# A change to a kernel

A Trainium2 kernel in raw Bass. Each change is traced through the code before it is run; then its result is given, and at the end why.

## The inputs

From the reference program:

~~~python
kernel_name = 'mk_macaron_d2_jaxref_r8_14e3b7'
~~~

The reference program's inputs, by name, type and shape:

~~~text
L0_attn_hidden_states: float32 [4, 512, 128]
L0_attn_attention_mask: float32 [4, 128]
L0_attn_rel_embeddings: float32 [64, 128]
L0_attn_Wq: float32 [128, 128]
L0_attn_bq: float32 [128]
L0_attn_Wk: float32 [128, 128]
L0_attn_bk: float32 [128]
L0_attn_Wv: float32 [128, 128]
L0_attn_bv: float32 [128]
L0_attn_Wo: float32 [128, 128]
L0_attn_bo: float32 [128]
L0_attn_ln_scale: float32 [128]
L0_attn_ln_bias: float32 [128]
L0_ffn_switch_w: float32 [128, 8]
L0_ffn_switch_b: float32 [8]
L0_ffn_w1: float32 [8, 128, 512]
L0_ffn_b1: float32 [8, 512]
L0_ffn_w2: float32 [8, 512, 128]
L0_ffn_b2: float32 [8, 128]
L1_attn_Wk: float32 [128, 128]
L1_attn_bk: float32 [128]
L1_attn_Wq: float32 [128, 128]
L1_attn_bq: float32 [128]
L1_attn_Wv: float32 [128, 128]
L1_attn_bv: float32 [128]
L1_attn_Wp: float32 [128, 128]
L1_attn_bp: float32 [128]
L1_ffn_signatures_raw: float32 [64, 128]
L1_ffn_knot_values: float32 [8]
L1_ffn_temperature: float32 [1]
L1_ffn_compress_w1: float32 [128, 32]
L1_ffn_compress_b1: float32 [32]
L1_ffn_compress_w2: float32 [32, 2]
L1_ffn_compress_b2: float32 [2]
L1_ffn_spline_w1: float32 [64, 2, 16]
L1_ffn_spline_b1: float32 [64, 16]
L1_ffn_spline_w2: float32 [64, 16, 1]
L1_ffn_spline_b2: float32 [64, 1]
L1_ffn_directions: float32 [64, 128]
L1_ffn_norm_gamma: float32 [128]
L1_ffn_norm_beta: float32 [128]
L1_ffn_output_scale: float32 [1]
~~~

## The kernel

This version passes the check below. Parts that the changes do not touch are left out, as marked.

~~~python
from contextlib import ExitStack, contextmanager
import numpy as np
import concourse.bass as bass
from concourse import mybir
F32 = mybir.dt.float32
BF16 = mybir.dt.bfloat16
I32 = mybir.dt.int32
ALU = mybir.AluOpType
ACT = mybir.ActivationFunctionType
AX = mybir.AxisListType
P = 128
B, S, D = 4, 512, 128
# ... lines 13 to 37 left out
HEADS, DH = 16, 8
# ... lines 39 to 41 left out
GROUP = 4
GROUPS = HEADS // GROUP
T4 = S // P
# ... lines 45 to 73 left out
TABLE_ROWS = HEADS * NP_
# ... lines 75 to 82 left out
assert CHUNK * TABLE_CHUNKS == TABLE_ROWS and CHUNK % HEADS == 0 and CHUNK <= P
BATCH_CHUNKS = 2 * (TABLE_CHUNKS + 1)
# ... lines 85 to 110 left out
ROWS_CHUNK = CHUNK // HEADS
# ... lines 112 to 118 left out
def row_address(b, row):
    return b * TAB_SPAN + MARGIN + row // ROWS_CHUNK * CHUNK_SPAN + row % ROWS_CHUNK * HEADS * S
# ... lines 121 to 127 left out
def host_tables():
# ... lines 129 to 134 left out
    return {
        "own_head": (p[:, None] // DH == np.arange(HEADS)).astype(np.float32),
# ... lines 137 to 141 left out
def attention_dram(nc):
    def dram(n, shape, dt=F32):
        return nc.dram_tensor(n, shape, dt).ap()
    return {
        "stack": [dram(f"stacked_{n}", (MARGIN + B * HEADS * 32 * FAR_PITCH,)) for n in "qk"],
# ... lines 147 to 149 left out
def keep_busy(pe, bank, ident, x, count):
    for _ in range(count):
        pe.matmul(bank, ident[:, :], x[:, 0:4, :].rearrange("p t d -> p (t d)"), start=True, stop=True)
# ... lines 153 to 161 left out
def constants_phase(nc, ctx, x, x_dram, xs_dram, switch):
    def sb(n, shape, dt=F32):
        return ctx.enter_context(nc.sbuf_tensor(f"c_{n}", shape, dt))
    c = {
        "ident": sb("ident", [P, P]),
# ... lines 167 to 188 left out
    with nc.Block() as block:
# ... lines 190 to 201 left out
        def _(dve):
            dve.memset(c["ident"][:, :], 1.0).then_inc(filled, 1)
# ... lines 204 to 210 left out
        def _(pool):
# ... lines 212 to 214 left out
            pool.affine_select(c["ident"][:, :], c["ident"][:, :], compare_op=ALU.is_equal, fill=0.0,
# ... lines 216 to 239 left out
def ffn_phase(nc, kept, name, x, arrivals, consts, w, scratch_dram, aside=None, late=None, closing=None):
    c = consts
    xs_dram, ys_dram = scratch_dram
    with ExitStack() as ctx:
# ... lines 244 to 246 left out
        def ps(n, shape, dt=F32):
            return ctx.enter_context(nc.psum_tensor(f"{name}_{n}", shape, dt))
# ... lines 249 to 262 left out
        xnT = sb("xnT", [P, TILES, P])
# ... lines 264 to 287 left out
        before = sb("before", [P, EXPERTS, EXPERTS])
# ... lines 289 to 306 left out
        if closing:
            closing.prepare(sb, ps, sem, psT, late.ps)
# ... lines 309 to 320 left out
        pos_ready, blanks_ready, rows_ready = sem("pos_ready"), sem("blanks_ready"), sem("rows_ready")
# ... lines 322 to 344 left out
        with nc.Block() as block:
            @block.sync
            def _(sp):
# ... lines 348 to 361 left out
                if late:
                    late.load(sp)
                sp.wait_ge(weights_in, FFN_LOADS * 16)
                sp.wait_ge(b1_ready, 1)
                sp.wait_ge(rows_ready, 1)
# ... lines 367 to 420 left out
            def _(act):
# ... lines 422 to 427 left out
                def copy_xnT(g):
                    act.wait_ge(xnT_psum, g + 1)
                    nc.scalar.copy(xnT[:, 4 * g:4 * g + 4, :], psT[:, g % 2, :, :]).then_inc(xnT_ready, 1)
# ... lines 431 to 489 left out
                act.wait_ge(rows_ready, 1)
# ... lines 491 to 509 left out
            def _(dve):
# ... lines 511 to 642 left out
                dve.scalar_tensor_tensor(packed_i[:, :], slot_row[:, 1, :], float(EXPERTS), owner[:, 1, :], ALU.mult, ALU.add)\
                    .then_inc(rows_ready, 1)
# ... lines 645 to 659 left out
                dve.wait_ge(rows_ready, 1)
# ... lines 661 to 676 left out
                if late:
                    late.shape(dve)
# ... lines 679 to 683 left out
            def _(pe):
                def turn_set(g):
                    for k in range(4):
                        t = 4 * g + k
                        pe.wait_ge(xn_ready, t + 1)
                        last = pe.transpose(psT[:, g % 2, k, :], xn[:, t, 0:D], c["ident"][:, :])
                    last.then_inc(xnT_psum, 1)
                def score(g):
                    pe.wait_ge(xnT_ready, g + 1)
                    for k in range(4):
                        last = pe.matmul(ps_logits(g)[:, k, :], xnT[:, 4 * g + k, :], switch_w[:, :], start=True, stop=True)
# ... lines 695 to 707 left out
                if closing:
                    closing.turn(pe, 0)
                    closing.turn(pe, 1)
                    closing.project(pe, 0)
                    closing.turn(pe, 2)
                    closing.project(pe, 1)
                    closing.turn(pe, 3)
# ... lines 715 to 744 left out
                pe.transpose(psU[:, 0, 0, 0:EXPERTS * FC], b1[:, :], c["ident"][0:EXPERTS * FC, 0:EXPERTS * FC]).then_inc(b1_psum, 1)
                pe.wait_ge(b1_ready, 1)
                def turn(s):
                    j = s % UNROLL
                    pe.wait_ge(xs_in[j], 16 * (turn_of(s) + 1))
                    if s >= 2:
                        pe.wait_ge(xsT_ready, s - 1)
                    pe.transpose(psT[:, s % 2, 0, :], xs[:, j, 0:D], c["ident"][:, :]).then_inc(xsT_psum, 1)
# ... lines 753 to 771 left out
                pe.wait_ge(rows_ready, 1)
                rows = {s: packed_of(pe, s) for s in range(OWNERS_AHEAD)}
                for s in range(SLOTS + DOWN_LAG):
# ... lines 775 to 780 left out
                    if s < SLOTS:
                        turn(s)
# ... lines 783 to 788 left out
                if late:
                    late.multiply(pe)
        clear_semaphores(nc, own_sems + (closing.own_sems() if closing else []))
class AttentionWeights:
    LOADS = 8
    BLOCK_STORES = 2 * B + 2
    SCALE = 1.0 / float(np.sqrt(np.float32(DH * 3)))
    def __init__(self, nc, ctx, name, consts, w, dram):
        self.nc, self.name, self.w, self.dram, self.ident = nc, name, w, dram, consts["ident"]
# ... lines 798 to 804 left out
        self.wv, self.bv = sb("wv", [P, D]), sb("bv", [P, D])
# ... lines 806 to 812 left out
    def scratch(self):
        with ExitStack() as ctx:
# ... lines 815 to 817 left out
            self.bq, self.bk, self.own_head = sb("bq", [P, 1]), sb("bk", [P, 1]), sb("own_head", [P, HEADS])
# ... lines 819 to 822 left out
    def load(self, sp):
        w = self.w
        for dst, src in ((self.wq, w["Wq"]), (self.wk, w["Wk"]), (self.rel, w["rel_embeddings"]), (self.own_head, w["own_head"]),
                         (self.bq, w["bq"].unsqueeze(1)), (self.bk, w["bk"].unsqueeze(1)), (self.wv, w["Wv"]),
                         (self.bv, w["bv"].unsqueeze(0).partition_broadcast(P))):
            sp.dma_start(dst[:, :], src).then_inc(self.loaded, 16)
    def store_blocks(self, sp, n):
        b, side = divmod(n, 2)
        dst = bass.AP(self.dram["stack"][side].tensor, MARGIN + (b * HEADS * 32 + 8) * FAR_PITCH,
                      [(32 * FAR_PITCH, HEADS), (FAR_PITCH, 24), (1, S)])
        src = bass.AP(self.w["block_rows"].tensor, side * 24 * S, [(0, HEADS), (S, 24), (1, S)])
# ... lines 834 to 840 left out
    def turn_weights(self, pe):
        ident = self.ident
        pe.wait_ge(self.loaded, 16 * self.LOADS)
        pe.transpose(self.ps[:, 0, 0:D], self.wq[:, :], ident[:, :])
        pe.transpose(self.ps[:, 0, D:2 * D], self.wk[:, :], ident[:, :])
        pe.transpose(self.ps[:, 0, 2 * D:2 * D + 2 * BUCKETS], self.rel[:, :], ident[0:2 * BUCKETS, 0:2 * BUCKETS])\
# ... lines 847 to 874 left out
    def spread_positions(self, dve):
        dve.wait_ge(self.pos_scaled, 1)
        for p0, n0, n in STRETCHES:
            wide = (P, n, HEADS)
            last = dve.tensor_tensor(self.pext[:, 0, n0 * HEADS:(n0 + n) * HEADS].rearrange("p (r h) -> p r h", h=HEADS),
                                     self.pos[:, p0:p0 + n].unsqueeze(2).broadcast_to(wide),
                                     self.own_head[:, :].unsqueeze(1).broadcast_to(wide), ALU.mult)
        last.then_inc(self.pos_spread, 1)
    def extend_positions(self, dve):
        pext = self.pext
        dve.wait_ge(self.pos_spread, 1)
        dve.tensor_copy(pext[:, 1, 0:TABLE_ROWS], pext[:, 0, 0:TABLE_ROWS])
        dve.tensor_scalar(pext[:, 0, TABLE_ROWS:], self.ident[:, :], self.SCALE, None, ALU.mult)
        dve.tensor_copy(pext[:, 1, TABLE_ROWS:], self.ident[:, :]).then_inc(self.pext_ready, 1)
    def copy_extended(self, act, side):
        act.wait_ge(self.wext_psum, 2 * side + 1)
        self.nc.scalar.copy(self.wext[:, side, 0:S], self.ps[:, 0, :]).then_inc(self.wext_copied, 1)
        act.wait_ge(self.wext_psum, 2 * side + 2)
        self.nc.scalar.copy(self.wext[:, side, S:], self.ps[:, 1, 0:EXT - S]).then_inc(self.wext_ready, 1)
    def copy_bias(self, act):
        act.wait_ge(self.bias_psum, 1)
        self.nc.scalar.copy(self.row_bias[:, :], self.ps[:, 0, 0:BATCH_CHUNKS]).then_inc(self.wext_ready, 1)
class ClosingWeights:
    def __init__(self, nc, ctx, name, w):
        def sb(n):
            return ctx.enter_context(nc.sbuf_tensor(f"{name}_{n}", [P, D], F32))
        self.wo, self.bo, self.ln_scale, self.ln_bias = sb("wo"), sb("bo"), sb("ln_scale"), sb("ln_bias")
        self.transfers = [(self.wo, w["Wo"])] + [(dst, w[n].unsqueeze(0).partition_broadcast(P))
                                                 for dst, n in ((self.bo, "bo"), (self.ln_scale, "ln_scale"), (self.ln_bias, "ln_bias"))]
        self.loaded = ctx.enter_context(nc.semaphore(f"{name}_loaded"))
        self.shifted = ctx.enter_context(nc.semaphore(f"{name}_shifted"))
    def load(self, sp):
        for dst, src in self.transfers:
            sp.dma_start(dst[:, :], src).then_inc(self.loaded, 16)
def relative_attend(nc, kept, name, x, xn, heads_out, consts, aside, closing, dram):
    c = consts
    ident = c["ident"]
    wext, row_bias, wv, bv = aside.wext, aside.row_bias, aside.wv, aside.bv
    with ExitStack() as ctx:
        own_sems = []
        def sb(n, shape, dt=F32):
            return ctx.enter_context(nc.sbuf_tensor(f"{name}_{n}", shape, dt))
        def ps(n, shape, dt=F32):
            return ctx.enter_context(nc.psum_tensor(f"{name}_{n}", shape, dt))
        def sem(n):
            own_sems.append(ctx.enter_context(nc.semaphore(f"{name}_{n}")))
            return own_sems[-1]
        GROUPS_ALL = B * GROUPS
        QUADS = GROUPS_ALL * T4
        SLOTS_ = 6
        ROW_BUFS = 4
        EARLY = 2 * BATCH_CHUNKS
        LAST = 3 * BATCH_CHUNKS
        stats, mv = sb("stats", [P, TILES, 6]), sb("mv", [P, TILES, 2])
        rstd, newton = sb("rstd", [P, TILES]), sb("newton", [P, 5, TILES])
        xnT = sb("xnT", [P, TILES, P])
        rows = sb("rows", [P, ROW_BUFS, S])
        v = sb("v", [P, TILES, HEADS, DH + 1])
        rows_q, rows_k = sb("rows_q", [P, NP_ * 64]), sb("rows_k", [P, NP_ * NARROW])
        near = sb("near", [P, 64 * WIN])
        qs, ks = sb("qs", [P, 2, S]), sb("ks", [P, 2, S])
        bias = sb("bias", [P, GROUP, BIAS_COLS])
        prob, neg_top = sb("prob", [P, SLOTS_, S]), sb("neg_top", [P, SLOTS_])
        probT = sb("probT", [P, 2, GROUP, T4, P])
# ... lines 939 to 947 stand in the diff
        v_psum, v_ready = sem("v_psum"), sem("v_ready")
        tab_psum, rows_ready = sem("tab_psum"), sem("rows_ready")
        rows_out = [sem(f"rows_out{k}") for k in range(ROW_BUFS)]
        rows_in, far_out = [sem(f"rows_in{k}") for k in range(TABLE_CHUNKS)], sem("far_out")
        odd_rows_in = [kept.enter_context(nc.semaphore(f"{name}_odd_rows_in{k}")) for k in range(TABLE_CHUNKS)]
        near_out = kept.enter_context(nc.semaphore(f"{name}_near_out"))
        first_near_out = [sem(f"first_near_out{half}") for half in range(2)]
        near_steps, near_dve, near_pool = sem("near_steps"), sem("near_dve"), sem("near_pool")
        tiles_in = [sem(f"tiles_in{k}") for k in range(2)]
        bias_in = [sem(f"bias_in{t}") for t in range(T4)]
        scores_psum, neg_ready, prob_ready, turned_psum = (
            sem("scores_psum"), sem("neg_ready"), sem("prob_ready"), sem("turned_psum"))
        copied_act, copied_dve = sem("copied_act"), sem("copied_dve")
        weighed, headT_ready, heads_turned, rates_ready, heads_ready = (
            sem("weighed"), sem("headT_ready"), sem("heads_turned"), sem("rates_ready"), sem("heads_ready"))
        def chunk_rows(m):
            return CHUNK if m % (TABLE_CHUNKS + 1) < TABLE_CHUNKS else P
        def chunk_of(k):
            order = [side * (TABLE_CHUNKS + 1) + n for n in (*CHUNK_ORDER, TABLE_CHUNKS) for side in range(2)]
            return order[k]
        def chunk_side(m):
            return m // (TABLE_CHUNKS + 1), m % (TABLE_CHUNKS + 1)
        def late_quad(cn):
            return cn - EARLY + 1 if cn < LAST else cn - LAST + 15
        late = {late_quad(cn): cn for cn in range(EARLY, B * BATCH_CHUNKS)}
        def view(what, offset, *dims):
            t = what[:, :].tensor
            return bass.AP(t, offset, [(t.shape[1], P), *dims])
        def half_view(what, half, offset, *dims):
            t = what[:, :].tensor
            return bass.AP(t, half * t.shape[1] + offset, [(2 * t.shape[1], P // 2), *dims])
        def load_half_rows(queue, half, place):
            pair, side = divmod(place, 2)
            k, arrived = CHUNK_ORDER[pair], (rows_in, odd_rows_in)[half][pair]
            queue.wait_ge(rows_out[place % ROW_BUFS], 16 * (place // ROW_BUFS + 1))
            if side == 0:
                r = k * ROWS_CHUNK
                queue.dma_start(half_view(rows_q, half, r * 64, (64, ROWS_CHUNK), (1, 64)),
                                bass.AP(dram["tab"][0].tensor, row_address(0, r) + half * HEADS // 2 * S,
                                        [(64, P // 2), (HEADS * S, ROWS_CHUNK), (1, 64)])).then_inc(arrived, 16)
            else:
                for n0, n1, start in NARROW_PIECES[k]:
                    queue.dma_start(half_view(rows_k, half, n0 * NARROW, (NARROW, n1 - n0), (1, NARROW)),
                                    bass.AP(dram["tab"][1].tensor, row_address(0, n0) + start - 64 + half * HEADS // 2 * S,
                                            [(64, P // 2), (HEADS * S, n1 - n0), (1, NARROW)])).then_inc(arrived, 16)
        def near_build(engine, b, between):
            def arrived(pair):
                engine.wait_ge(rows_in[pair], 16 * PAIR_LOADS[pair] * (b + 1))
                if b == 0:
                    engine.wait_ge(odd_rows_in[pair], 16 * PAIR_LOADS[pair])
            arrived(0)
            arrived(1)
            for a in range(0, 64, 16):
                for rows_, c0, c1 in ((LEFT_ROW, 0, a + 16 + 64 - LEFT), (RIGHT_ROW, a + 64 - RIGHT, WIN)):
                    last = engine.tensor_tensor(
                        view(near, a * WIN + c0, (WIN, 16), (1, c1 - c0)), view(rows_q, rows_ * 64 + a, (1, 16), (0, c1 - c0)),
                        view(rows_k, rows_ * NARROW + c0 - NARROW_AT[rows_], (0, 16), (1, c1 - c0)), ALU.add)
            between(last)
            for pair in range(TABLE_CHUNKS):
                if pair >= 2:
# ... lines 1008 to 1014 left out
        with nc.Block() as block:
            @block.sync
            def _(sp):
                def store_chunk(cn):
                    b, m = cn // BATCH_CHUNKS, chunk_of(cn % BATCH_CHUNKS)
                    side, k = chunk_side(m)
                    sp.wait_ge(rows_ready, cn + 1)
                    if k < TABLE_CHUNKS:
                        dst = bass.AP(dram["tab"][side].tensor, row_address(b, k * ROWS_CHUNK), [(S, CHUNK), (1, S)])
                    else:
                        dst = bass.AP(dram["stack"][side].tensor, MARGIN + b * HEADS * 32 * FAR_PITCH,
                                      [(32 * FAR_PITCH, HEADS), (FAR_PITCH, DH), (1, S)])
# ... lines 1027 to 1030 left out
                def load_q_rows(b, k, arrived):
                    r = k * ROWS_CHUNK
                    sp.dma_start(view(rows_q, r * 64, (64, ROWS_CHUNK), (1, 64)),
                                 bass.AP(dram["tab"][0].tensor, row_address(b, r),
                                         [(64, P), (HEADS * S, ROWS_CHUNK), (1, 64)])).then_inc(arrived, 16)
                def load_k_rows(b, k, arrived):
                    for n0, n1, start in NARROW_PIECES[k]:
                        sp.dma_start(view(rows_k, n0 * NARROW, (NARROW, n1 - n0), (1, NARROW)),
                                     bass.AP(dram["tab"][1].tensor, row_address(b, n0) + start - 64,
                                             [(64, P), (HEADS * S, n1 - n0), (1, NARROW)])).then_inc(arrived, 16)
# ... lines 1041 to 1050 left out
                def store_far(b, part):
# ... lines 1052 to 1054 left out
                    dst = bass.AP(dram["stack"][side].tensor, MARGIN + (b * HEADS * 32 + first) * FAR_PITCH + col,
                                  [(32 * FAR_PITCH, HEADS), (FAR_PITCH + 64, 6), (1, FAR_LEN)])
                    src = bass.AP(dram["tab"][side].tensor, row_address(b, row) + col,
                                  [(S, HEADS), (64, 6), (1, FAR_LEN)])
                    sp.dma_start(dst, src).then_inc(far_out, 16)
                def load_tiles(n):
                    for side, dst in enumerate((qs, ks)):
                        src = bass.AP(dram["stack"][side].tensor, MARGIN + n * GROUP * 32 * FAR_PITCH, [(FAR_PITCH, P), (1, S)])
                        sp.dma_start(dst[:, n % 2, :], src).then_inc(tiles_in[n % 2], 16)
                def load_bias(n, t):
                    for s in range(2):
                        src = bass.AP(dram["near"].tensor, n * GROUP * (NB * 64 * WIN) + (2 * t + s) * (64 * WIN),
                                      [(WIN, 64), (NB * 64 * WIN, GROUP), (1, WIN)])
# ... lines 1068 to 1079 left out
                for cn in range(2 * TABLE_CHUNKS, EARLY - ROW_BUFS):
# ... lines 1081 to 1093 left out
                for cn in range(EARLY - ROW_BUFS, EARLY):
# ... lines 1095 to 1097 left out
                for n in range(GROUPS_ALL):
# ... lines 1099 to 1106 left out
                    for t in range(T4):
                        if n:
# ... lines 1109 to 1111 left out
                            elif g == 0 and t == 0:
                                sp.wait_ge(near_out, 16 * len(LATER_PIECES) * b)
                            load_bias(n, t)
                        if n and T4 * (n - 1) + t in late:
                            store_chunk(late[T4 * (n - 1) + t])
# ... lines 1117 to 1121 left out
                            for place in range(4):
                                wait_chunk((b + 1) * BATCH_CHUNKS + place)
                            store_far(b + 1, t)
            @block.gpsimd
            def _(pool):
                def store_near(b, q0, q1):
                    part = 64 * WIN
                    own = [(part, P), (1, (q1 - q0) * WIN)]
                    pool.dma_start(bass.AP(dram["near"].tensor, b * P * part + q0 * WIN, own),
                                   bass.AP(near[:, :].tensor, q0 * WIN, own)).then_inc(near_out, 16)
                pool.wait_ge(xn_ready, T4)
                pool.memset(bias[:, :, :], 0.0).then_inc(filled, 1)
                for place in range(2 * TABLE_CHUNKS):
                    load_half_rows(pool, 1, place)
                steps = 0
                def between(last):
                    nonlocal steps
                    steps += 1
                    last.then_inc(near_steps, 1)
                    pool.wait_ge(near_steps, steps)
                for b in range(1, B):
                    if b == 1:
                        for half in range(2):
                            pool.wait_ge(first_near_out[half], 16)
                    near_build(pool, b, between).then_inc(near_pool, 1)
                    pool.wait_ge(near_pool, b)
                    for k, (q0, q1) in enumerate(LATER_PIECES):
                        store_near(b, q0, q1)
                        pool.wait_ge(near_out, 16 * (len(LATER_PIECES) * (b - 1) + k + 1))
                full = (P, TILES, D)
                pool.wait_ge(closing.loaded, 16 * len(closing.transfers))
                pool.wait_ge(xn_ready, TILES)
                pool.wait_ge(xT_psum, B)
                pool.tensor_tensor(xn[:, :, :], xn[:, :, :], closing.bo[:, :].unsqueeze(1).broadcast_to(full), ALU.add).then_inc(closing.shifted, 1)
                pool.tensor_tensor(x[:, :, :], x[:, :, :], closing.ln_bias[:, :].unsqueeze(1).broadcast_to(full), ALU.add).then_inc(closing.shifted, 1)
            @block.scalar
            def _(act):
                def root(n, a, e):
                    act.wait_ge(var_ready, n)
                    nc.scalar.activation(newton[:, 0, a:e], mv[:, a:e, 1], ACT.Sqrt, bias=c["eps5"][:, 0:1]).then_inc(std_ready, 1)
                def copy_xT(g):
                    act.wait_ge(xT_psum, g + 1)
                    nc.scalar.copy(xnT[:, 4 * g:4 * g + 4, :], ps_t[:, g % 2, :, :]).then_inc(xT_ready, 1)
                def copy_rows(cn, bank):
                    m = chunk_of(cn % BATCH_CHUNKS)
                    n = chunk_rows(m)
                    act.wait_ge(tab_psum, cn + 1)
                    if cn >= ROW_BUFS:
                        act.wait_ge(rows_out[cn % ROW_BUFS], 16 * (cn // ROW_BUFS))
                    nc.scalar.activation(rows[0:n, cn % ROW_BUFS, :], bank[0:n, :], ACT.Identity,
                                         bias=row_bias[0:n, m:m + 1]).then_inc(rows_ready, 1)
                root(1, 0, T4)
                copy_xT(0)
                act.wait_ge(aside.wext_ready, 3)
                copy_rows(0, ps_s[:, 0, :])
                root(2, T4, TILES)
                for cn in range(1, 2 * TABLE_CHUNKS):
                    copy_rows(cn, ps_s[:, cn % 4, :])
                for g in range(1, 4):
                    copy_xT(g)
                for cn in range(2 * TABLE_CHUNKS, EARLY):
# ... lines 1183 to 1189 stand in the diff
                    nc.scalar.activation(prob[:, k, :], prob[:, k, :], ACT.Exp, bias=neg_top[:, k:k + 1], scale=-1.0)\
                        .then_inc(prob_ready, 1)
                def copy_heads(q):
# ... lines 1193 to 1200 stand in the diff
                    if q < QUADS:
                        exp(4 * q)
                        exp(4 * q + 1)
                    if 2 <= q < QUADS + 2:
                        copy_heads(q - 2)
# ... lines 1206 to 1213 stand in the diff
                def statistics(a, e):
                    for t in range(a, e):
                        last = dve.bn_stats(stats[:, t, :], x[:, t, :])
                    done(last)
                    for t in range(a, e):
                        last = dve.bn_aggr(mv[:, t, :], stats[:, t, :])
                    last.then_inc(var_ready, 1)
                def normalise(n, a, e):
                    dve.wait_ge(std_ready, n)
                    done(dve.reciprocal(rstd[:, a:e], newton[:, 0, a:e]))
                    done(dve.scalar_tensor_tensor(newton[:, 1, a:e], mv[:, a:e, 1], 1e-5, rstd[:, a:e], ALU.add, ALU.mult))
                    done(dve.scalar_tensor_tensor(newton[:, 2, a:e], newton[:, 1, a:e], -0.5, rstd[:, a:e], ALU.mult, ALU.mult))
                    done(dve.scalar_tensor_tensor(newton[:, 4, a:e], newton[:, 2, a:e], 1.5, rstd[:, a:e], ALU.add, ALU.mult))
                    for t in range(a, e):
                        dve.tensor_scalar(xn[:, t, :], x[:, t, :], mv[:, t, 0:1], newton[:, 4, t:t + 1],
                                          ALU.subtract, ALU.mult).then_inc(xn_ready, 1)
                statistics(0, T4)
                normalise(1, 0, T4)
                done(dve.memset(v[:, :, :, DH:], 1.0))
                statistics(T4, TILES)
                normalise(2, T4, TILES)
                def between(last):
                    done(last)
                near_build(dve, 0, between).then_inc(near_dve, 1)
# ... lines 1238 to 1249 stand in the diff
                    dve.wait_ge(scores_psum, u + 1)
                    if j == 0:
                        dve.wait_ge(bias_in[t], 32 * n + 32)
                    if u >= SLOTS_:
                        dve.wait_ge(turned_psum, u - SLOTS_ + 1)
                    at = FIRST_KEY[t]
                    dve.tensor_tensor_reduce(out=prob[:, k, :], in0=ps_s[:, j, :], in1=bias[:, j, at:at + S], scale=-1.0,
                                             scalar=HUGE, op0=ALU.add, op1=ALU.min,
# ... lines 1258 to 1264 stand in the diff
                    dve.tensor_tensor(heads_out[:, t, n, :].rearrange("p (j d) -> p j d", j=GROUP), by_head[:, :, 0:DH],
                                      rate[:, :].unsqueeze(2).broadcast_to((P, GROUP, DH)), ALU.mult).then_inc(heads_ready, 1)
                for q in range(QUADS + 4):
                    if 2 <= q < QUADS + 2:
                        copy_turned(4 * (q - 2) + 2)
                        copy_turned(4 * (q - 2) + 3)
                    if q < QUADS:
                        for j in range(GROUP):
                            add_terms(4 * q + j)
                    if 3 <= q < QUADS + 3:
                        close_heads(q - 3)
            @block.tensor
            def _(pe):
                def turn_tokens(g):
                    for k in range(4):
                        t = 4 * g + k
                        pe.wait_ge(xn_ready, t + 1)
                        if g >= 2 and k == 0:
                            pe.wait_ge(xT_ready, g - 1)
                        last = pe.transpose(ps_t[:, g % 2, k, :], xn[:, t, :], ident[:, :])
                    last.then_inc(xT_psum, 1)
                def row_products(cn, bank):
                    b, m = cn // BATCH_CHUNKS, chunk_of(cn % BATCH_CHUNKS)
                    side, k = chunk_side(m)
                    n = chunk_rows(m)
                    pe.matmul(bank[0:n, :], wext[:, side, k * CHUNK:k * CHUNK + n],
                              xnT[:, T4 * b:T4 * b + T4, :].rearrange("p t q -> p (t q)"), start=True, stop=True).then_inc(tab_psum, 1)
                turn_tokens(0)
                pe.wait_ge(xT_ready, 1)
                pe.wait_ge(aside.wext_ready, 3)
                def early(cn):
                    if cn >= 4:
                        pe.wait_ge(rows_ready, cn - 3)
                    row_products(cn, ps_s[:, cn % 4, :])
                for cn in range(2 * TABLE_CHUNKS):
                    early(cn)
                for g in range(1, 4):
                    turn_tokens(g)
                for cn in range(2 * TABLE_CHUNKS, BATCH_CHUNKS):
                    early(cn)
                pe.wait_ge(xT_ready, 4)
                for cn in range(BATCH_CHUNKS, EARLY):
                    early(cn)
                for b in range(B):
# ... lines 1309 to 1315 stand in the diff
                def score(q):
                    n, t = divmod(q, T4)
                    if t == 0:
                        pe.wait_ge(tiles_in[n % 2], 32 * (n // 2) + 32)
                    if q:
                        pe.wait_ge(neg_ready, 4 * q)
                    for j in range(GROUP):
                        r = slice(32 * j, 32 * j + 32)
                        pe.matmul(ps_s[:, j, :], qs[r, n % 2, t * P:t * P + P], ks[r, n % 2, :], start=True, stop=True,
                                  tile_position=(32 * j, 0)).then_inc(scores_psum, 1)
# ... lines 1326 to 1338 stand in the diff
                    b, g = divmod(n, GROUPS)
                    pe.wait_ge(copied_act, 2 * q + 2)
                    pe.wait_ge(copied_dve, 2 * q + 2)
                    if q:
# ... lines 1343 to 1377 stand in the diff
        self.nc, self.name, self.x, self.c = nc, name, x, consts
        self.xn = ctx.enter_context(nc.sbuf_tensor(f"{name}_xn", [P, TILES, D], F32))
        self.heads = ctx.enter_context(nc.sbuf_tensor(f"{name}_heads", [P, T4, B * GROUPS, GROUP * DH], F32))
        self.weights = ClosingWeights(nc, ctx, f"{name}c", w)
    def prepare(self, sb, ps, sem, psT, second_bank):
        self.headsT, self.y = sb("headsT", [P, TILES, P]), sb("y", [P, TILES, D])
        self.scaled, self.gained = sb("scaled", [P, TILES, D]), sb("gained", [P, TILES, D])
        self.stats, self.mv = sb("y_stats", [P, TILES, 6]), sb("y_mv", [P, TILES, 2])
        self.newton = sb("y_newton", [P, 7, TILES])
        first_bank = ps("ps_y", [P, 512])
        self.psT = psT
        self.y_banks = [bank[:, :].rearrange("p (t d) -> p t d", t=T4) for bank in (first_bank, second_bank)]
        self.chain = sem("y_chain")
        self.turned, self.headsT_ready, self.y_psum, self.y_read = sem("heads_turned"), sem("headsT_ready"), sem("y_psum"), sem("y_read")
        self.var_ready, self.log_ready, self.std_ready, self.mean_ready = sem("y_var"), sem("y_log"), sem("y_std"), sem("y_mean")
        self.scaled_ready = sem("scaled_ready")
    def own_sems(self):
        return [self.weights.loaded, self.weights.shifted]
    def tiles(self, b):
        return slice(T4 * b, T4 * b + T4)
    def turn(self, pe, b):
        if b == 0:
            pe.wait_ge(self.weights.loaded, 16 * len(self.weights.transfers))
        if b >= 2:
            pe.wait_ge(self.headsT_ready, b - 1)
        for t in range(T4):
            last = pe.transpose(self.psT[:, b % 2, t, :],
                                self.heads[:, t, b * GROUPS:(b + 1) * GROUPS, :].rearrange("p g k -> p (g k)"), self.c["ident"][:, :])
        last.then_inc(self.turned, 1)
    def project(self, pe, b):
        pe.wait_ge(self.headsT_ready, b + 1)
        if b >= 2:
            pe.wait_ge(self.y_read, b - 1)
        for t in range(T4):
            last = pe.matmul(self.y_banks[b % 2][:, t, :], self.headsT[:, T4 * b + t, :], self.weights.wo[:, :], start=True, stop=True)
        last.then_inc(self.y_psum, 1)
    def copy_turned(self, act, b):
        act.wait_ge(self.turned, b + 1)
        self.nc.scalar.copy(self.headsT[:, self.tiles(b), :], self.psT[:, b % 2, :, :]).then_inc(self.headsT_ready, 1)
    def deviate(self, act, b):
        ts = self.tiles(b)
        act.wait_ge(self.var_ready, b + 1)
        self.nc.scalar.activation(self.newton[:, 0, ts], self.mv[:, ts, 1], ACT.Ln, bias=self.c["eps7"][:, 0:1]).then_inc(self.log_ready, 1)
        act.wait_ge(self.log_ready, b + 1)
        self.nc.scalar.activation(self.newton[:, 1, ts], self.newton[:, 0, ts], ACT.Exp, scale=-0.5).then_inc(self.std_ready, 1)
    def scale(self, act, b):
        act.wait_ge(self.mean_ready, b + 1)
        for t in range(T4 * b, T4 * b + T4):
            self.nc.scalar.activation(self.scaled[:, t, :], self.y[:, t, :], ACT.Identity, bias=self.newton[:, 6, t:t + 1],
                                      scale=self.newton[:, 5, t:t + 1]).then_inc(self.scaled_ready, 1)
    def start_vector(self, dve):
        self.done = chain_on(dve, self.chain)
        dve.wait_ge(self.weights.shifted, 2)
    def combine(self, dve, b):
        done, ts = self.done, self.tiles(b)
        dve.wait_ge(self.y_psum, b + 1)
        add = dve.tensor_tensor(self.y[:, ts, :], self.y_banks[b % 2], self.xn[:, ts, :], ALU.add).then_inc(self.y_read, 1)
        dve.wait_ge(self.y_read, b + 1)
        for t in range(T4 * b, T4 * b + T4):
            last = dve.bn_stats(self.stats[:, t, :], self.y[:, t, :])
# ... lines 1438 to 1454 left out
class LayerOneWeights:
    def __init__(self, nc, ctx, name, consts, spline, causal):
        self.nc, self.ident, self.segment_ids = nc, consts["ident"], consts["segment_ids"]
# ... lines 1458 to 1516 left out
    def multiply(self, pe):
        pe.wait_ge(self.sigs_ready, 1)
        pe.transpose(self.ps[:, 0:SIGS], self.sigs[:, :], self.ident[0:SIGS, 0:SIGS])
        pe.transpose(self.ps[:, D:2 * D], self.w_v[:, :], self.ident[:, :])
        pe.transpose(self.ps[:, 2 * D:3 * D], self.b_v[:, :], self.ident[:, :]).then_inc(self.turned_psum, 1)
# ... lines 1522 to 1622 left out
def spline_phase(nc, name, x, consts, lw, opening, opened, out=None):
# ... lines 1624 to 1626 left out
    with ExitStack() as ctx:
# ... lines 1628 to 1633 left out
        xn, xnT = opening.xn, sb("xnT", [P, TILES, P])
# ... lines 1635 to 1670 left out
        with nc.Block() as block:
# ... lines 1672 to 1688 left out
            def _(act):
# ... lines 1690 to 1694 left out
                def copy_xnT(g):
                    act.wait_ge(xnT_psum, g + 1)
                    nc.scalar.copy(xnT[:, 4 * g:4 * g + 4, :], psT[:, g % 2, :, :]).then_inc(xnT_ready, 1)
# ... lines 1698 to 1705 left out
                def copy_hotT(g):
                    act.wait_ge(hotT_psum, g + 1)
                    nc.scalar.copy(tile_hotT[:, 4 * g:4 * g + 4, :].rearrange("p k q -> p (k q)"), ps_hot[:, g % 2, :]).then_inc(hotT_ready, 1)
# ... lines 1709 to 1865 left out
            def _(pe):
                def turn_tiles(g):
                    if g >= 2:
                        pe.wait_ge(xnT_ready, g - 1)
                    for k in range(4):
                        t = 4 * g + k
                        opening.await_tile(pe, t)
                        last = pe.transpose(psT[:, g % 2, k, :], xn[:, t, :], c["ident"][:, :])
                    last.then_inc(xnT_psum, 1)
                def score(g):
                    pe.wait_ge(xnT_ready, g + 1)
                    for k in range(4):
                        last = pe.matmul(ps_scores[:, g, k, :], xnT[:, 4 * g + k, :], lw.score_w[:, :], start=True, stop=True)
                    last.then_inc(scores_ready, 1)
                def squeeze(g):
                    pe.matmul(ps_h[COMP * g:COMP * g + COMP, :], lw.cw1[:, :], xnT[:, 4 * g:4 * g + 4, :].rearrange("p k q -> p (k q)"),
# ... lines 1882 to 1888 left out
                def turn_hots(g):
                    pe.wait_ge(*((h_ready, 1) if g < 2 else (hotT_ready, g - 1)))
                    pe.wait_ge(hot_ready, g // 2 + 1)
                    for k in range(4):
                        last = pe.transpose(ps_hot[:, g % 2, k * P:(k + 1) * P], tile_hot[:, 4 * g + k, :], c["ident"][:, :])
# ... lines 1894 to 1900 left out
                if not opened:
                    keep_busy(pe, banks[:, 6, :], c["ident"], x, 3)
# ... lines 1903 to 1916 left out
                keep_busy(pe, banks[:, 6, :], c["ident"], x, 2)
                compress()
                pe.wait_ge(picks_ready, 2)
                keep_busy(pe, banks[:, 6, :], c["ident"], x, 4)
# ... lines 1921 to 1926 left out
                keep_busy(pe, banks[:, 6, :], c["ident"], x, 2)
# ... lines 1928 to 1934 left out
def causal_phase(nc, name, x, consts, lw, opening):
    c = consts
    T = S // P
    with ExitStack() as ctx:
# ... lines 1939 to 1941 left out
        def ps(n, shape, dt=F32):
            return ctx.enter_context(nc.psum_tensor(f"{name}_{n}", shape, dt))
# ... lines 1944 to 1946 left out
        xn, xnT = sb("xn", [P, TILES, D]), sb("xnT", [P, TILES, P])
# ... lines 1948 to 1968 left out
        with nc.Block() as block:
            @block.scalar
            def _(act):
# ... lines 1972 to 1981 left out
                def copy_xT(b):
                    act.wait_ge(xT_psum, b + 1)
                    nc.scalar.copy(xnT[:, batch(b), :].rearrange("p t q -> p (t q)"), ps_turn[:, :]).then_inc(xT_ready, 1)
# ... lines 1985 to 2112 left out
            def _(pe):
                def turn(b):
                    if b:
                        pe.wait_ge(v_ready, b)
                    for t in range(T * b, T * b + T):
                        pe.wait_ge(*((xn_by_dve, t + 1) if b == 0 else (xn_by_act, t + 1 - T)))
                        last = pe.transpose(ps_turn[:, (t % T) * P:(t % T + 1) * P], xn[:, t, :], c["ident"][:, :])
                    last.then_inc(xT_psum, 1)
                def keys_and_queries(b, n):
# ... lines 2122 to 2124 left out
                    for side in (2 * n, 2 * n + 1):
                        last = pe.matmul(ps_kq[:, side, :], lw.w_kq[:, side, :], xnT[:, batch(b), :].rearrange("p t q -> p (t q)"),
                                         start=True, stop=True)
                    last.then_inc(kq_psum, 1)
                def values(b):
                    pe.wait_ge(xT_ready, b + 1)
                    for t in range(T):
                        last = pe.matmul(ps_turn[:, t * D:(t + 1) * D], xnT[:, T * b + t, :], lw.w_v[:, :], start=True, stop=True)
# ... lines 2133 to 2150 left out
                keep_busy(pe, ps_out[:, :], c["ident"], x, 2)
                turn(0)
# ... lines 2153 to 2155 left out
                turn(1)
# ... lines 2157 to 2159 left out
                for b in range(B):
# ... lines 2161 to 2168 left out
                    if b + 2 < B:
                        turn(b + 2)
# ... lines 2171 to 2214 left out
~~~

## The check

Each version is built for the chip and then run in the instruction-level simulator with its race detector on. The run must end, and the outputs must be finite and agree with the reference within bounds. A version can fail by a data race, a semaphore race, a deadlock, NaN or inf, wrong values, a read of memory that it has not written, or a refusal by the build. The simulator fills memory that was never written with NaN and refuses most reads of bytes that still belong to an earlier tile.

## Change 1, to the kernel above

~~~diff
--- before.py
+++ after.py
@@ -939,9 +939,11 @@
         headT = sb("headT", [P, P])
         rate = sb("rate", [P, GROUP])
         ps_s = ps("ps_s", [P, GROUP, S])
-        ps_t = ps("ps_t", [P, 2, T4, P])
-        ps_c = ps("ps_c", [P, S])
-        ps_g = ps("ps_g", [P, S])
+        ps_t = ps("ps_t", [P, 3, T4, P])
+        ps_cg = ps("ps_cg", [P, S])
+        ps_c, ps_g = ps_cg[:, 0:P], ps_cg[:, P:2 * P]
+        ps_row = ps_t[:, 2, :, :].rearrange("p t q -> p (t q)")
+        BANK_OF = (0, 1, 2, 0)
         filled, chain = sem("filled"), sem("chain")
         var_ready, std_ready = sem("var_ready"), sem("std_ready")
         xn_ready, xT_psum, xT_ready = sem("xn_ready"), sem("xT_psum"), sem("xT_ready")
@@ -1183,7 +1185,7 @@
                     copy_rows(cn, ps_s[:, cn % 4, :])
                 def copy_turned(u):
                     act.wait_ge(turned_psum, u + 1)
-                    nc.scalar.copy(probT[:, u // GROUP % 2, u % GROUP, :, :], ps_t[:, u % 2, :, :]).then_inc(copied_act, 1)
+                    nc.scalar.copy(probT[:, u // GROUP % 2, u % GROUP, :, :], ps_t[:, BANK_OF[u % GROUP], :, :]).then_inc(copied_act, 1)
                 def exp(u):
                     act.wait_ge(neg_ready, u + 1)
                     k = u % SLOTS_
@@ -1193,8 +1195,10 @@
                     act.wait_ge(weighed, q + 1)
                     if q:
                         act.wait_ge(heads_turned, q)
-                    nc.scalar.copy(headT[:, :], ps_c[:, 0:P]).then_inc(headT_ready, 1)
+                    nc.scalar.copy(headT[:, :], ps_c).then_inc(headT_ready, 1)
                 for q in range(QUADS + 3):
+                    if q in late:
+                        copy_rows(late[q], ps_row)
                     if 1 <= q <= QUADS:
                         copy_turned(4 * (q - 1))
                         copy_turned(4 * (q - 1) + 1)
@@ -1206,8 +1210,6 @@
                     if q < QUADS:
                         exp(4 * q + 2)
                         exp(4 * q + 3)
-                    if q in late:
-                        copy_rows(late[q], ps_g[:, :])
             @block.vector
             def _(dve):
                 done = chain_on(dve, chain)
@@ -1238,12 +1240,12 @@
                 for b in range(B):
                     dve.wait_ge(v_psum, b + 1)
                     dve.tensor_tensor(v[:, T4 * b:T4 * b + T4, :, 0:DH],
-                                      (ps_c, ps_g)[b % 2][:, :].rearrange("p (t h d) -> p t h d", t=T4, h=HEADS),
+                                      (ps_cg[:, :], ps_row)[b % 2].rearrange("p (t h d) -> p t h d", t=T4, h=HEADS),
                                       bv[:, :].rearrange("p (h d) -> p h d", h=HEADS).unsqueeze(1).broadcast_to((P, T4, HEADS, DH)),
                                       ALU.add).then_inc(v_ready, 1)
                 def copy_turned(u):
                     dve.wait_ge(turned_psum, u + 1)
-                    dve.tensor_copy(probT[:, u // GROUP % 2, u % GROUP, :, :], ps_t[:, u % 2, :, :]).then_inc(copied_dve, 1)
+                    dve.tensor_copy(probT[:, u // GROUP % 2, u % GROUP, :, :], ps_t[:, BANK_OF[u % GROUP], :, :]).then_inc(copied_dve, 1)
                 def add_terms(u):
                     n, t, j = u // 16, u // GROUP % T4, u % GROUP
                     k = u % SLOTS_
@@ -1258,7 +1260,7 @@
                                              accum_out=neg_top[:, k:k + 1]).then_inc(neg_ready, 1)
                 def close_heads(q):
                     n, t = divmod(q, T4)
-                    by_head = ps_g[:, 0:P].rearrange("p (j k) -> p j k", j=GROUP)
+                    by_head = ps_g.rearrange("p (j k) -> p j k", j=GROUP)
                     dve.wait_ge(heads_turned, q + 1)
                     dve.reciprocal(rate[:, :], by_head[:, :, DH]).then_inc(rates_ready, 1)
                     dve.wait_ge(rates_ready, q + 1)
@@ -1309,7 +1311,7 @@
                     if b >= 2:
                         pe.wait_ge(v_ready, b - 1)
                     for t in range(T4):
-                        last = pe.matmul((ps_c, ps_g)[b % 2][:, t * P:t * P + P], xnT[:, T4 * b + t, :], wv[:, :], start=True, stop=True)
+                        last = pe.matmul((ps_cg[:, :], ps_row)[b % 2][:, t * P:t * P + P], xnT[:, T4 * b + t, :], wv[:, :], start=True, stop=True)
                     last.then_inc(v_psum, 1)
                 pe.wait_ge(rows_ready, EARLY)
                 pe.wait_ge(v_ready, B)
@@ -1326,13 +1328,14 @@
                 def turn(u):
                     q, j = divmod(u, GROUP)
                     pe.wait_ge(prob_ready, u + 1)
-                    if j < 2:
-                        if q:
-                            pe.wait_ge(copied_dve, 2 * q - 1 + j)
-                    else:
-                        pe.wait_ge(copied_act, 2 * q - 1 + j)
+                    if j == 3:
+                        pe.wait_ge(copied_act, 2 * q + 1)
+                    elif q:
+                        pe.wait_ge(*((copied_dve, 2 * q), (copied_act, 2 * q), (copied_dve, 2 * q - 1))[j])
+                    if j == 2 and q + 1 in late:
+                        pe.wait_ge(rows_ready, late[q + 1] + 1)
                     for i in range(T4):
-                        last = pe.transpose(ps_t[:, u % 2, i, :], prob[:, u % SLOTS_, i * P:(i + 1) * P], ident[:, :])
+                        last = pe.transpose(ps_t[:, BANK_OF[j], i, :], prob[:, u % SLOTS_, i * P:(i + 1) * P], ident[:, :])
                     last.then_inc(turned_psum, 1)
                 def weigh(q):
                     n, t = divmod(q, T4)
@@ -1343,35 +1346,28 @@
                         pe.wait_ge(headT_ready, q)
                     for i in range(T4):
                         for j in range(GROUP):
-                            last = pe.matmul(ps_c[32 * j:32 * j + DH + 1, 0:P], v[:, T4 * b + i, GROUP * g + j, :],
+                            last = pe.matmul(ps_c[32 * j:32 * j + DH + 1, :], v[:, T4 * b + i, GROUP * g + j, :],
                                              probT[:, q % 2, j, i, :], start=(i == 0), stop=(i == T4 - 1), tile_position=(0, 32 * j))
                     last.then_inc(weighed, 1)
                 def turn_heads(q):
                     pe.wait_ge(headT_ready, q + 1)
                     if q:
                         pe.wait_ge(heads_ready, q)
-                    pe.transpose(ps_g[:, 0:P], headT[:, :], ident[:, :]).then_inc(heads_turned, 1)
+                    pe.transpose(ps_g, headT[:, :], ident[:, :]).then_inc(heads_turned, 1)
                 for q in range(QUADS + 3):
                     if q < QUADS:
                         score(q)
+                    if q in late:
+                        if q >= 2:
+                            pe.wait_ge(copied_dve, 2 * (q - 2) + 1)
+                        row_products(late[q], ps_row)
                     if 3 <= q:
-                        if q - 1 in late:
-                            pe.wait_ge(rows_ready, late[q - 1] + 1)
                         turn_heads(q - 3)
                     if 1 <= q <= QUADS:
-                        turn(4 * (q - 1))
-                        turn(4 * (q - 1) + 1)
+                        for j in range(GROUP):
+                            turn(4 * (q - 1) + j)
                     if 2 <= q < QUADS + 2:
                         weigh(q - 2)
-                    if 1 <= q <= QUADS:
-                        turn(4 * (q - 1) + 2)
-                        turn(4 * (q - 1) + 3)
-                    if q in late:
-                        if late[q] == EARLY + 1:
-                            pe.wait_ge(rows_ready, late[q])
-                        if 3 <= q:
-                            pe.wait_ge(heads_ready, q - 2)
-                        row_products(late[q], ps_g[:, :])
         clear_semaphores(nc, own_sems + aside.own_sems)
 class AttentionClosing:
     def __init__(self, nc, ctx, name, x, consts, w):
~~~

### Trace

1. The hunks, in order.
- Allocation: `ps_t` grows to [P, 3, T4, P]; `ps_c` and `ps_g` become columns 0:128 and 128:256 of one tensor `ps_cg`; `ps_row` is slot 2 of `ps_t`; `BANK_OF = (0, 1, 2, 0)`.
- ScalarE `copy_turned` reads slot `BANK_OF[u % GROUP]`.
- ScalarE `copy_heads` reads the new `ps_c`; the late `copy_rows` moves to the top of the trip and reads `ps_row`.
- The old late `copy_rows` at the end of the trip is removed.
- VectorE v add reads `ps_cg` or `ps_row`; its `copy_turned` uses `BANK_OF`.
- VectorE `close_heads` reads the new `ps_g`.
- TensorE v matmuls write `ps_cg` or `ps_row`.
- `turn`: new waits on `copied_act`, `copied_dve`, `rows_ready`; target slot `BANK_OF[j]`.
- `weigh` and `turn_heads` write the new views. Loop order becomes score, late `row_products`, `turn_heads(q-3)`, four turns, `weigh(q-2)`. The waits `rows_ready >= late[q-1]+1`, `rows_ready >= late[q]` and `heads_ready >= q-2` go.

2. PSUM space. `ps_s` is 4 x 512 fp32, 4 banks; `ps_t` is 3 x 512 fp32, 3 banks; `ps_cg` is 512 fp32, 1 bank. The sum is 8, equal to the earlier 4+2+1+1. `ps_c` and `ps_g` now lie in one 2 KiB bank. All operands are fp32 PSUM, touched only by TensorE, ScalarE and VectorE, and each matmul output is at most 512 columns. The build has no ground here to refuse.

3. The v phase. b = 0 writes `ps_cg`, b = 1 `ps_row`, b = 2 `ps_cg` after `v_ready >= 1`, b = 3 `ps_row` after `v_ready >= 2`. Is slot 2 free at b = 1? `turn_tokens` uses only slots `g % 2`, so nothing else touches it. `pe.wait_ge(v_ready, B)` puts all four reads before the main loop.

4. Who reads which slot. Per quad q, ScalarE copies j = 0, 1 (slots 0, 1; `copied_act` reaches 2q+1, 2q+2). VectorE copies j = 2, 3 (slots 2, 0; `copied_dve` reaches 2q+1, 2q+2).
- j = 0 writes slot 0; the last reader is VectorE j = 3 of q-1, count 2(q-1)+2 = 2q. The wait is `(copied_dve, 2 * q)`.
- j = 1 writes slot 1; the last reader is ScalarE j = 1 of q-1, count 2q. The wait is `(copied_act, 2 * q)`.
- j = 2 writes slot 2; the last reader is VectorE j = 2 of q-1, count 2q-1. The wait matches.
- j = 3 writes slot 0; the last reader is ScalarE j = 0 of q, count 2q+1. The wait matches, and it applies at q = 0 as well (value 1).
For q = 63 the values are 126, 126, 125, 127, within the totals of 128. The rotation is guarded.

5. Late rows in slot 2. In trip q, `row_products(late[q], ps_row)` follows `copied_dve >= 2(q-2)+1`, which is the VectorE read of slot 2 for quad q-2, the last quad turned (in trip q-1). The next write of slot 2 is turn j = 2 of quad q-1, where `q + 1 in late` holds and `rows_ready >= late[q]+1` is waited for. For the first late trip, `late_quad(EARLY) = 1`: no turn has happened, `v_ready >= 4` covers slot 2, and turn j = 2 of quad 0 passes the test `1 in late`. Consecutive late trips are ordered by the same `rows_ready` wait, which replaces the removed ones.

6. Can the new order hang? TensorE trip q, turn j = 2 needs `copy_rows(late[q])` at the top of ScalarE trip q. That needs `tab_psum`, issued earlier in TensorE trip q, and `rows_out` of chunk cn-4. The `rows_out` increments and most of the sync loop are left out; the printed `store_chunk(late[T4 * (n - 1) + t])` is four quads behind. Turn j = 0 of quad q-1 needs `copied_dve >= 2(q-1)`, the copies of quad q-2 at the top of VectorE trip q, behind `close_heads(q-4)`, whose transpose was issued in TensorE trip q-1. Turn j = 3 needs ScalarE `copy_turned(4(q-1))` in trip q, whose own wait is for turn j = 0. `turn_heads(q-3)` needs `copy_heads(q-3)` of ScalarE trip q-1, after `weigh(q-3)` in TensorE trip q-1. The printed lines form no cycle.

7. The shared bank `ps_cg`. Accessors: `weigh` writes columns 0:128, `copy_heads` reads them, `turn_heads` writes 128:256, `close_heads` reads them. The Trainium skill, "PSUM — Partial Sum Buffer", states that two different engines on one bank and quadrant at once collide, even on disjoint columns and even read against read. `weigh` writes partitions 32j to 32j+8 for j = 0..3, all four quadrants; `close_heads` and `copy_heads` read all 128 partitions. Each cross-engine pair therefore needs an order.
- `turn_heads(q)` against `copy_heads(q)`: `headT_ready >= q+1` closes it. `copy_heads(q+1)` waits `heads_turned >= q+1`.
- `turn_heads(q)` against `close_heads(q-1)`: `heads_ready >= q` closes it.
- `weigh(q)` against `copy_heads(q-1)`: `headT_ready >= q` closes it.
- Written-bits: the transpose falls between complete `weigh` groups, and each group restarts with `start=(i == 0)` in its own quadrant, so no open sum is cleared.

8. `weigh(p)` against `close_heads(p-1)`. With p = 1: TensorE trip 3 issues `turn_heads(0)`, turns 8 to 11, then `weigh(1)`. VectorE trip 3 issues `copy_turned(6)`, `copy_turned(7)`, `add_terms(12..15)`, then `close_heads(0)`. What orders `weigh(1)` and `close_heads(0)`?
- `weigh(1)` waits `copied_act >= 4`, `copied_dve >= 4`, `headT_ready >= 1`. The fourth `copied_dve` increment is `copy_turned(7)`, at the top of VectorE trip 3, before `close_heads(0)`.
- Turns 8 to 11 wait `copied_dve >= 4` and `>= 3`, the same point, and `prob_ready` up to 12, which follows `add_terms(11)` in VectorE trip 2.
- `turn_heads(0)` has no `heads_ready` wait; `score(3)` waits `neg_ready >= 12`, VectorE trip 2.
- In the other direction, `close_heads(0)` waits `heads_turned >= 1`, raised before `weigh(1)`; `add_terms(15)` waits `scores_psum >= 16` and `turned_psum >= 10`, both raised before `weigh(1)`.
Neither waits on the other. The TensorE write to columns 0:128 and the VectorE reads `by_head[:, :, DH]` and `by_head[:, :, 0:DH]` of columns 128:256 share a bank and all quadrants, unordered. The same holds for p = 30 (trip 32, `close_heads(29)`) and p = 63 (trip 65, `close_heads(62)`). With separate banks this pair needed no order.

9. `copy_heads(p)` against `close_heads(p-1)`. `copy_heads(1)` in ScalarE trip 3 waits `weighed >= 2` and `heads_turned >= 1`; the preceding `exp(12)`, `exp(13)` wait `neg_ready` up to 14, raised before `close_heads(0)`. No wait for `heads_ready >= p` reaches ScalarE before `copy_heads(p)`, so a ScalarE read and a VectorE read of one bank are unordered too.

10. Unwritten bytes. `copy_heads` reads 128 partitions of columns 0:128, and `turn_heads` writes columns 128:256 before `close_heads` reads them. The v matmuls at b = 0 and 2 wrote all of `ps_cg` first, so every byte read has a writer.

11. Weighing. Space, slot rotation, late rows and initialisation close. The missing order in step 8 exists in the semaphore graph on every schedule, first at trip 3, and step 9 follows in the same trip. The addresses are disjoint, so the fault is one of bank, not of bytes. A hang through the unprinted sync lines is unsupported by what is printed and ranks below. The forecast is a PSUM bank conflict on `ps_cg` between `weigh(1)` and `close_heads(0)`.

Verdict before the run: it fails with a data race (chance of passing: 14 in 100).

### Result

The version failed with a data race.

~~~text
PsumBankConflict: PSUM bank conflict (core 0): PE WRITE(l0am_ps_cg) and the earlier DVE READ(l0am_ps_cg) both use PSUM bank 7, partitions 0-31, and nothing orders them: the earlier instruction is DVE instruction #360 and engine PE is only synchronized with DVE instructions through #351.
Prior Instruction I-6282 : DVE Reciprocal wait:S[l0am_heads_turned]>=1 out=[dt.float32@l0am_rate_set:[[4, 128], [1, 4]]] in=[dt.float32@l0am_ps_cg_set+136:[[512, 128], [32, 4]]]  update:S[l0am_rates_ready]++1
Current Instruction I-7788 :  PE Matmult wait:S[l0am_headT_ready]>=1 out=[dt.float32@l0am_ps_cg_set:[[512, 9], [1, 128]]] in=[dt.float32@l0am_probT_set+2048:[[4096, 128], [1, 128]], dt.float32@l0am_v_set:[[2304, 128], [1, 9]]] start_tensor_calc=True stop_tensor_calc=False tile_size=(128, 32) tile_position=(0, 0) 
~~~

## Trying a fix

Step 8 found this: Reciprocal I-6282 in `close_heads` and Matmult I-7788 in `weigh` share bank 7 through `l0am_ps_cg`, with PE synchronised only through DVE instruction #351. `weigh(q)` must wait for `heads_ready >= q`; `weighed` then carries that order to `copy_heads`, closing step 9.

~~~diff
--- before.py
+++ after.py
@@ -1345,4 +1345,5 @@
                     if q:
                         pe.wait_ge(headT_ready, q)
+                        pe.wait_ge(heads_ready, q)
                     for i in range(T4):
                         for j in range(GROUP):
~~~

`heads_ready` follows both bank reads of `close_heads(q-1)`, so the matmuls and the later ScalarE copy come after them. The new risk is a cycle. `close_heads(q-1)` follows `add_terms` up to 4q+11, which needs `turned_psum >= 4q+6`; that turn, `score(q+2)` and `turn_heads(q-1)` precede `weigh(q)`. No printed cycle appears. The unprinted sync waits, which the late-row order leans on, remain the main doubt. Chance of passing: 88 in 100.

The patched version passed the check.

The run confirms that the added wait orders the pair and closes no cycle in the simulator; it was not run on a chip. The patch cures the fault. It gives up the overlap of `weigh(q)` with `close_heads(q-1)` and keeps the shared bank. The older `heads_ready` wait in `turn_heads` is now redundant, as `weigh(q)` comes earlier on TensorE. No other printed place needs mending.

## Why change 1 failed

The deciding rule comes from the Trainium skill, "PSUM — Partial Sum Buffer": two engines in one bank and quadrant at once collide, even on disjoint columns. Before the change, `ps_c` and `ps_g` were separate banks, and that separation protected `weigh` and `close_heads` without any wait.

On a chip, by that page, an overlap raises `PSUM_COLLISION` and colliding reads mostly return wrong data (not run).

The trace in hindsight. Step 8 decided it: it named the pair and trip, and showed that the `copied_dve` wait is satisfied too early to give an order. The run confirms that the checker refuses the pair although the columns are disjoint.

The conflict of step 9 was not reported, because the run stopped at the first one; it follows from the code (not run). Step 6 rested on left-out sync lines; the patched version ends in the simulator without a change to the sync code, which settles the hang doubt there only.

To carry over. When a change merges two PSUM tensors into one bank, list every pair of accesses by different engines to that bank and quadrant, disjoint columns and read against read included, and find the wait that orders each pair across neighbouring loop trips.
